# A change to a kernel

A Trainium2 kernel in raw Bass. Each change is traced through the code before it is run; then its result is given, and at the end why.

## The inputs

From the reference program:

~~~python
kernel_name = 'mk_lm_tower_d1_tok_ids1024_r4_2e9097'
~~~

The reference program's inputs, by name, type and shape:

~~~text
x: int32 [8, 512]
L0_tok_freqs: float32 [18]
L0_tok_W: float32 [256, 36]
L0_tok_b: float32 [256]
L0_tok_pad_embed: float32 [256]
L0_attn_w_qkv: float32 [768, 256]
L0_attn_w_out: float32 [256, 256]
L0_ffn_W_fc: float32 [1024, 256]
L0_ffn_ln_w: float32 [1024]
L0_ffn_ln_b: float32 [1024]
L0_ffn_W_proj: float32 [256, 1024]
~~~

## The kernel

This version passes the check below. Parts that the changes do not touch are left out, as marked.

~~~python
import concourse.bass as bass
from concourse import mybir
from contextlib import ExitStack
F32 = mybir.dt.float32
BF16 = mybir.dt.bfloat16
F16 = mybir.dt.float16
I32 = mybir.dt.int32
ALU = mybir.AluOpType
ACT = mybir.ActivationFunctionType
AX = mybir.AxisListType
P = 128
NSEQ, TILES = 8, 4
SEQ = TILES * P
D, HID = 256, 1024
HEADS, HD = 16, 16
GROUPS, GH = 4, 4
KD = D // P
HC = HID // P
NFREQ = 18
FEAT = 2 * NFREQ + 2
NT = NSEQ * TILES
TICKS = 11
SLOTS = 6
ROWS = SLOTS * HD
MROWS = 3
LOOP = (2, 6)
LN_EPS = 1e-5
EPS = 1e-6
TWO_PI = 6.283185307179586
MAGIC = 1.5 * 2.0 ** 23
NEG = -1.0e30
PI_A = round(TWO_PI * 2 ** 9) / 2 ** 9
PI_B = round((TWO_PI - PI_A) * 2 ** 27) / 2 ** 27
PI_C = TWO_PI - PI_A - PI_B
MAX_CHUNKS = [(0, 0, 4), (1, 0, 2), (1, 2, 2)] + [(2, h, 1) for h in range(GH)] + [(3, h, 1) for h in range(GH)]
SCORE_CHUNKS = [(0, h, 1) for h in range(GH)] + [(1, h, 1) for h in range(GH)] + [(2, 0, 2), (2, 2, 2), (3, 0, 4)]
LAST_CHUNK = [3, 7, 9, 10]
P_OFF = [0, 4 * SEQ, 4 * SEQ + 4 * 384, 4 * SEQ + 4 * 384 + 4 * 256]
P_LEN = 4 * (512 + 384 + 256 + 128)
ZT_TICK = {0: 0, 1: 1, 2: 2, 3: 3, 5: 4, 6: 5, 7: 6, 8: 7}
BANK_ORDER = ([(0, n) for n in ("down0", "attn", "attnT0", "attnT1", "proj0", "proj1")]
              + [(1, n) for n in ("down1", "attn", "gamma", "xT0", "xT1")]
              + [(2, n) for n in ("attn", "bias")]
              + [(3, n) for n in ("zT0", "zT1", "zT2", "zT3", "attn", "zT4", "zT5", "zT6", "zT7")])
def within(s, lo, hi):
    return lo <= s <= hi if isinstance(s, int) else lo < hi
def at_most(n, most):
    return min(n, most) if isinstance(n, int) else n
def bank_present(s, g, name):
    if name in ("gamma", "bias"):
        return s == 0
    if name == "attn":
        return (1 <= s <= NSEQ) if g == 0 else (0 <= s < NSEQ)
    if name.startswith("down"):
        return 2 <= s <= NSEQ + 1
    return 1 <= s <= NSEQ
def bank_use(s, g, name):
    at = s if isinstance(s, int) else LOOP[0]
    n = sum(bank_present(x, gg, nm) for x in range(at) for gg, nm in BANK_ORDER)
    n += sum(bank_present(at, gg, nm) for gg, nm in BANK_ORDER[:BANK_ORDER.index((g, name))])
    if isinstance(s, int):
        return n
    each = sum(bank_present(LOOP[0], gg, nm) for gg, nm in BANK_ORDER)
    return s * each + (n - LOOP[0] * each)
def score_fill(s, g):
    if isinstance(s, int):
        return TICKS * min(max(4 * s + g, 0), NT) + 2 * TILES * min(max(s - 1 + (g > 2), 0), NSEQ)
    return (TICKS * 4 + 2 * TILES) * s + (TICKS * g + 2 * TILES * (-1 + (g > 2)))
def score_fill_at(s, g):
    return score_fill(s, g) + (2 * TILES if g == 2 and within(s, 1, NSEQ) else 0)
def layer_program(nc, x, freqs, tokw, tokb, tokpad, wqkv, wout, wfc, wproj, lnw, lnw_row, lnb,
                  rope_cos, rope_sin, ident_d, ident_d_b, tri_d, out):
    with ExitStack() as ctx:
        def sb(name, shape, dt):
            return ctx.enter_context(nc.sbuf_tensor(name, shape, dt))
        def pb(name):
            return ctx.enter_context(nc.psum_tensor(name, [P, 512], F32))
        def sem(name):
            return ctx.enter_context(nc.semaphore(name))
        feat_scr = nc.dram_tensor("feat_scr", [NSEQ, TILES, FEAT, P], F32, kind="Internal").ap()
        part_scr = nc.dram_tensor("part_scr", [NSEQ, 3, 4, P, SEQ], BF16, kind="Internal").ap()
        v_scr = nc.dram_tensor("v_scr", [NSEQ, P, TILES, HEADS, 2 * HD], F32, kind="Internal").ap()
        resid = sb("resid", [P, NSEQ, TILES, D], F32)
# ... lines 84 to 88 left out
        parts = [sb(f"parts{i}", [P, 4, SEQ], BF16) for i in range(3)]
# ... lines 90 to 97 left out
        w_tok = sb("w_tok", [P, D], F32)
        feat_cur = sb("feat_cur", [P, 2, P], F32)
        cos_t = sb("cos_t", [P, TILES, 2, 64], F32)
        sin_t = sb("sin_t", [P, TILES, 2, 64], F32)
        ident = sb("ident", [P, P], F32)
        ident_b = sb("ident_b", [P, P], BF16)
        tri = sb("tri", [P, P], BF16)
        xn = sb("xn", [P, D], F32)
        xn_t = sb("xn_t", [P, D], F32)
# ... lines 107 to 109 left out
        rest = sb("rest", [P, 512], F32)
# ... lines 111 to 123 left out
        st1, mv1, ve1, rs1 = sb("st1", [P, 6], F32), sb("mv1", [P, 2], F32), sb("ve1", [P, 1], F32), sb("rs1", [P, 1], F32)
# ... lines 125 to 144 left out
        pv_bank = pb("pv_bank")
        tile_bank = pb("tile_bank")
        qk_bank = pb("qk_bank")
# ... lines 148 to 152 left out
        dve_passed, pe_passed, pool_passed, sp_passed = sem("dve_passed"), sem("pe_passed"), sem("pool_passed"), sem("sp_passed")
        down_ready, prologue_set = sem("down_ready"), sem("prologue_set")
        feat_in = [sem(f"feat_in{g}") for g in range(4)]
        embedded, resid_kept, ln1_hop = sem("embedded"), sem("resid_kept"), sem("ln1_hop")
        ln1_var, ln1_rstd, ln1_done = sem("ln1_var"), sem("ln1_rstd"), sem("ln1_done")
        xnT_ps, xnT_sb, qk_ps, v_ps, v_kept = sem("xnT_ps"), sem("xnT_sb"), sem("qk_ps"), sem("v_ps"), sem("v_kept")
        rope_terms, rope_done, qkT_ps = sem("rope_terms"), sem("rope_done"), sem("qkT_ps")
        part_a, rest_done, part_b, part_c = sem("part_a"), sem("rest_done"), sem("part_b"), sem("part_c")
# ... lines 161 to 164 left out
        max_split, maxT_ps, maxT_sb = sem("max_split"), sem("maxT_ps"), sem("maxT_sb")
# ... lines 166 to 174 left out
        def wait(eng, s, n):
            if not isinstance(n, int) or n > 0:
                eng.wait_ge(s, n)
        def apart(eng, passed):
            eng.sem_inc(passed, 1)
        def walk(eng, step):
            for s in range(-2, LOOP[0]):
                for g in range(4):
                    step(s, g)
            with eng.Fori(LOOP[0], LOOP[1]) as s:
                for g in range(4):
                    step(s, g)
            for s in range(LOOP[1], NSEQ + 2):
                for g in range(4):
                    step(s, g)
        def max_group(s, g, lead):
            return (s, g + lead) if g + lead < 4 else (s + 1, g + lead - 4)
        block = ctx.enter_context(nc.Block())
        @block.sync
        def _(sp):
            sp.dma_start(xi[:, :], x).then_inc(x_in, 16)
            sp.dma_start(freq_sb[:, :], freqs).then_inc(x_in, 16)
            sp.dma_start(ident[:, :], ident_d).then_inc(w3_in, 16)
            sp.wait_ge(prologue_set, 1)
            sp.dma_start(w_tok[0:2 * NFREQ, :], tokw).then_inc(w3_in, 16)
            sp.dma_start(w_tok[2 * NFREQ:2 * NFREQ + 1, :], tokb).then_inc(w3_in, 16)
            sp.dma_start(w_tok[2 * NFREQ + 1:FEAT, :], tokpad).then_inc(w3_in, 16)
            sp.dma_start(ident_b[:, :], ident_d_b).then_inc(w3_in, 16)
            sp.dma_start(tri[:, :], tri_d).then_inc(w3_in, 16)
            sp.wait_ge(featT_sb, NT // 4)
            sp.wait_ge(thresholds, 1)
            sp.dma_start(feat_scr.rearrange("s t f p -> f (s t) p"),
                         feat_t.rearrange("f (j p) -> f j p", p=P)).then_inc(feat_out, 16)
            sp.wait_ge(feat_out, 16)
            def step(s, g):
                T = 4 * s + g
                if within(s, -2, NSEQ - 3):
                    wait(sp, embedded, T + 7)
                    sp.dma_start(feat_cur[0:FEAT, g % 2, :], feat_scr[s + 2, g]).then_inc(feat_in[g], 16)
                if g == 0 and within(s, -1, NSEQ - 2):
                    sp.wait_ge(part_c, 4 * (s + 2))
                    for i in range(3):
                        sp.dma_start(part_scr[s + 1, i].rearrange("c r t -> r c t"), parts[i][:, :, :]).then_inc(parts_out, 16)
                    sp.dma_start(v_scr[s + 1], v_stage[:, :, :, :]).then_inc(parts_out, 16)
                q, r = (s, 3) if g == 0 else (s + 1, g - 1)
                if within(q, 0, NSEQ - 1):
                    sp.wait_ge(parts_out, 64 * (q + 1))
                    apart(sp, sp_passed)
                    if within(q, 1, NSEQ):
                        sp.wait_ge(score_full, score_fill(s, g))
                    half = slice((r % 2) * 64, (r % 2) * 64 + 64)
                    for side, pack in ((0, q_pack), (2, k_pack)):
                        src = part_scr[q, :, side + r // 2, half, :].rearrange("i (d h) t -> i d (h t)", h=GH)
                        if side == 0:
                            views = [(0, 48, src[0:3]), (48, 80, src[0:2]), (80, 96, src[0:1])]
                        else:
                            views = [(0, 48, src[0:1].broadcast_to([3, HD, GH * SEQ])),
                                     (48, 80, src[1:2].broadcast_to([2, HD, GH * SEQ])), (80, 96, src[2:3])]
                        for a, b, view in views:
                            sp.dma_start(pack[a:b, r, :], view).then_inc(packs_in[r], 16)
                mq, mr = max_group(s, g, 1)
                if within(mq, 0, NSEQ - 1):
                    sp.wait_ge(maxT_sb, T + 2)
                    sp.dma_start(q_pack[ROWS:ROWS + MROWS, mr, :], max_rows[:, :]).then_inc(rows_in[mr], 16)
                if within(q, 0, NSEQ - 1):
                    if within(q, 1, NSEQ):
                        sp.wait_ge(pv_done, 4 * T)
                    sp.dma_start(v_cur[:, r, :, :, :], v_scr[q, :, :, r * GH:(r + 1) * GH, :]).then_inc(v_in[r], 16)
                if g < 2 and within(s, 2, NSEQ + 1):
                    sp.wait_ge(bank_read, bank_use(s, g, f"down{g}") + 1)
                    sp.dma_start(out[s - 2, 2 * g:2 * g + 2].rearrange("t p d -> p t d"), out_sb[:, g, :, :]).then_inc(stored[g], 16)
            walk(sp, step)
            for i in range(2):
                sp.wait_ge(stored[i], 16 * NSEQ)
        @block.gpsimd
        def _(pool):
            pool.memset(m_half[:, :], -0.5).then_inc(consts_set, 1)
            pool.memset(ones[:, :], 1.0).then_inc(consts_set, 1)
            pool.wait_ge(consts_set, 2)
            def pow_half(dst, src, var, rstd, n):
                pool.wait_ge(var, n)
                pool.tensor_tensor(dst, src, m_half[:, 0:dst.shape[1]], ALU.pow).then_inc(rstd, 1)
            def diagonal(s, g, kt, T):
                pool.wait_ge(score_read, score_fill_at(s, g) + LAST_CHUNK[kt] + 1)
                apart(pool, pool_passed)
                n = P * (TILES - kt)
                v = probs[:, P_OFF[kt]:P_OFF[kt] + GH * n].rearrange("p (h q) -> p h q", h=GH)[:, :, 0:P]
                pool.affine_select(out=v, in_=v, compare_op=ALU.is_ge, fill=0.0, base=0,
                                   pattern=[[0, GH], [1, P]], channel_multiplier=-1).then_inc(diag_done, 1)
            def step(s, g):
                T = 4 * s + g
                n = T + 9
                tile, score = within(s, -2, NSEQ - 3), within(s, 0, NSEQ - 1)
                if within(s if g else s - 1, 0, NSEQ - 1):
                    ps_, pg = (s, g - 1) if g else (s - 1, 3)
                    diagonal(ps_, pg, 3, T - 1)
                if g == 1 and within(s, 1, NSEQ):
                    pow_half(rs2[:, :], ve2[:, :], ln2_var, ln2_rstd, s)
                if g == 2 and within(s, 1, NSEQ):
                    pow_half(rs3[:, :], ve3[:, :], ln3_var, ln3_rstd, s)
                if tile:
                    pow_half(rs1[:, :], ve1[:, :], ln1_var, ln1_rstd, n)
                if score:
                    diagonal(s, g, 0, T)
                if tile:
                    pool.wait_ge(rope_terms, n)
                    wait(pool, qkT_ps, n - 1)
                    pool.tensor_tensor(roped[:, :], rope_a[:, :], rope_b[:, :], ALU.add).then_inc(rope_done, 1)
                if score:
                    diagonal(s, g, 1, T)
                if g == 1 and within(s, 1, NSEQ):
                    pool.wait_ge(ln2_done, 4 * s)
                    if isinstance(s, int) and s == 1:
                        pool.wait_ge(bank_read, bank_use(0, 2, "bias") + 1)
                    r4 = resid[:, s - 1, :, :]
                    pool.tensor_tensor(r4, r4, bias_row[:, :].unsqueeze(1).broadcast_to([P, TILES, D]), ALU.add).then_inc(biased, 1)
                if score:
                    diagonal(s, g, 2, T)
                if tile:
                    pool.wait_ge(part_b, n)
                    pool.tensor_tensor(parts[2][:, :, g * P:(g + 1) * P], rest[:, :].rearrange("p (c t) -> p c t", c=4),
                                       parts[1][:, :, g * P:(g + 1) * P], ALU.subtract).then_inc(part_c, 1)
            walk(pool, step)
        @block.scalar
        def _(act):
            act.dma_start(w_qkv[:, :, :], wqkv.rearrange("(c p) n -> p c n", p=P)).then_inc(weights_in, 16)
# ... lines 301 to 314 left out
            def exp_chunk(s, g, i, T):
                kt, h, nh = SCORE_CHUNKS[i]
                n = P * (TILES - kt)
                fill = score_fill_at(s, g) + i
                act.wait_ge(score_full, fill + 1)
                if i in (0, 4, 8, 10):
                    wait(act, pv_done, 4 * (T - 1) + kt + 1)
                a = P_OFF[kt] + h * n
                act.activation(probs[:, a:a + nh * n], score_bank[(g + i) % 2][:, 0:nh * n], ACT.Exp).then_inc(score_read, 1)
            def step(s, g):
                T = 4 * s + g
                n = T + 9
                tile, score, outp = within(s, -2, NSEQ - 3), within(s, 0, NSEQ - 1), within(s, 1, NSEQ)
                mq, mr = max_group(s, g, 1)
                if g == 2 and outp:
                    for b in range(2 * TILES):
                        fill = score_fill(s, g) + b
                        act.wait_ge(score_full, fill + 1)
                        act.activation(gelu[:, b // 2, (b % 2) * 512:(b % 2) * 512 + 512],
                                       score_bank[b % 2][:, :], ACT.Gelu).then_inc(score_read, 1)
                for t in range(TICKS):
                    if score:
                        exp_chunk(s, g, t, T)
                    if t == 1 and within(mq, 0, NSEQ - 1):
                        act.wait_ge(maxT_ps, T + 2)
                        if within(mq if mr else mq - 1, 0, NSEQ):
                            act.wait_ge(rows_in[(mr - 1) % 4], 16 * ((mq if mr else mq - 1) + 1))
                        act.activation(max_rows[:, :], qk_bank[0:3 * GH * TILES, 0:P // 2].bitcast(BF16), ACT.Copy).then_inc(maxT_sb, 1)
                    if t == 2 and tile:
                        act.wait_ge(embedded, n)
                        act.activation(resid[:, s + 2, g, :], tile_bank[:, 0:D], ACT.Copy).then_inc(resid_kept, 1)
                    if t == 3 and within(s if g else s - 1, 0, NSEQ - 1):
                        act.wait_ge(pv_done, 4 * T)
                        act.activation(o_sb[:, :], pv_bank[:, :], ACT.Copy).then_inc(o_kept, 1)
                    if t == 4 and tile:
                        act.wait_ge(xnT_ps, n)
                        act.activation(xn_t[:, :], tile_bank[:, D:2 * D], ACT.Copy).then_inc(xnT_sb, 1)
                    if g == 0 and t in (6, 7) and outp:
                        act.wait_ge(bank_full, bank_use(s, g, f"attnT{t - 6}") + 1)
                        act.activation(attn_t[:, t - 6, :], out_bank[:, :], ACT.Copy).then_inc(bank_read, 1)
                    if g == 1 and t in (6, 8) and outp:
                        i = (t - 6) // 2
                        act.wait_ge(bank_full, bank_use(s, g, f"xT{i}") + 1)
                        act.activation(x_hi[:, 2 * i:2 * i + 2, :, :].rearrange("p a c n -> p (a c n)"), out_bank[:, :], ACT.Copy).then_inc(x_hi_done, 1)
                    if t == 7 and tile:
                        act.wait_ge(v_ps, n)
                        if g == 0:
                            wait(act, parts_out, 64 * (s + 2))
                        act.activation(v_stage[:, g, :, 0:HD], tile_bank[:, 0:D].rearrange("p (h e) -> p h e", e=HD), ACT.Copy).then_inc(v_kept, 1)
                    if g == 3 and t in ZT_TICK and outp:
                        c = ZT_TICK[t]
                        act.wait_ge(bank_full, bank_use(s, g, f"zT{c}") + 1)
                        wait(act, y_lo_done, HC * (s - 1) + c)
                        act.activation(y_sb[:, :], out_bank[:, :], ACT.Copy, scale=lnw_s[:, c:c + 1]).then_inc(bank_read, 1)
                    if t == 9 and tile:
                        act.wait_ge(qkT_ps, n)
                        act.activation(parts[0][:, :, g * P:(g + 1) * P], tile_bank[:, :].rearrange("p (c t) -> p c t", c=4), ACT.Copy).then_inc(part_a, 1)
            walk(act, step)
        @block.vector
        def _(dve):
            def hop(sm, n, instruction):
                instruction.then_inc(sm, 1)
                dve.wait_ge(sm, n)
            def maximum_chunk(s, g, i, T):
                block_, h, nh = MAX_CHUNKS[i]
                n = P * (block_ + 1)
                use = TICKS * (T + 2) + i
                dve.wait_ge(max_full, use + 1)
                dve.tensor_reduce(out=neg_max[:, h:h + nh, block_], in_=max_bank[(g + i) % 2][:, 0:nh * n].rearrange("p (h k) -> p h k", h=nh),
                                  axis=AX.X, op=ALU.max, negate=True).then_inc(max_read, 1)
            def step(s, g):
                T = 4 * s + g
                n = T + 9
                tile, outp = within(s, -2, NSEQ - 3), within(s, 1, NSEQ)
                if within(s if g else s - 1, -2, NSEQ - 3):
                    m = n - 1
                    pg = (g - 1) % 4
                    dve.wait_ge(part_a, m)
                    wait(dve, part_c, m - 1)
                    hop(rest_done, m, dve.tensor_tensor(rest[:, :].rearrange("p (c t) -> p c t", c=4), tile_bank[:, :].rearrange("p (c t) -> p c t", c=4),
                                                        parts[0][:, :, pg * P:(pg + 1) * P], ALU.subtract))
                    dve.tensor_copy(parts[1][:, :, pg * P:(pg + 1) * P], rest[:, :].rearrange("p (c t) -> p c t", c=4)).then_inc(part_b, 1)
                mq, mr = max_group(s, g, 1)
                if within(mq, 0, NSEQ - 1):
                    k = 3 * (T + 1)
                    dve.wait_ge(max_read, TICKS * (T + 2))
                    wait(dve, maxT_ps, T + 1)
                    hop(max_hop, k + 1, dve.tensor_copy(max_parts[:, 0, :, :], neg_max[:, :, :]))
                    hop(max_hop, k + 2, dve.tensor_tensor(max_rest[:, :, :], neg_max[:, :, :], max_parts[:, 0, :, :], ALU.subtract))
                    hop(max_hop, k + 3, dve.tensor_copy(max_parts[:, 1, :, :], max_rest[:, :, :]))
                    dve.tensor_tensor(max_parts[:, 2, :, :], max_rest[:, :, :], max_parts[:, 1, :, :], ALU.subtract).then_inc(max_split, 1)
                xq, _ = max_group(s, g, 2)
                maxi = within(xq, 0, NSEQ - 1)
                start = 0
                if g == 2 and outp:
# ... lines 410 to 425 left out
                for t in range(TICKS):
                    if maxi and start + t < TICKS:
                        maximum_chunk(s, g, start + t, T)
                    if t == 2 and tile:
                        dve.wait_ge(resid_kept, n)
                        k = 2 * (n - 1)
                        apart(dve, dve_passed)
                        hop(ln1_hop, k + 1, dve.bn_stats(st1[:, :], resid[:, s + 2, g, :]))
                        apart(dve, dve_passed)
                        hop(ln1_hop, k + 2, dve.bn_aggr(mv1[:, :], st1[:, :]))
                        dve.tensor_scalar(ve1[:, :], mv1[:, 1:2], LN_EPS, None, ALU.add).then_inc(ln1_var, 1)
                    if g == 0 and t == 0 and within(s, 2, NSEQ + 1) or g == 1 and t == 1 and within(s, 2, NSEQ + 1):
                        dve.wait_ge(bank_full, bank_use(s, g, f"down{g}") + 1)
                        dve.wait_ge(biased, s - 1)
                        if within(s, 3, NSEQ + 2):
                            dve.wait_ge(stored[g], 16 * (s - 2))
                        dve.scalar_tensor_tensor(out_sb[:, g, :, :], out_bank[:, :].rearrange("p (t d) -> p t d", t=2), w_max[:, :],
                                                 resid[:, s - 2, 2 * g:2 * g + 2, :], ALU.mult, ALU.add).then_inc(bank_read, 1)
                    if t == 3 and tile:
                        dve.wait_ge(ln1_rstd, n)
                        wait(dve, xnT_ps, n - 1)
                        dve.tensor_scalar(xn[:, :], resid[:, s + 2, g, :], mv1[:, 0:1], rs1[:, :], ALU.subtract, ALU.mult).then_inc(ln1_done, 1)
                    if t == 5 and within(s if g else s - 1, 0, NSEQ - 1):
                        pg = (g - 1) % 4
                        dve.wait_ge(bank_full, bank_use(s, g, "attn") + 1)
# ... lines 451 to 478 left out
                        dve.wait_ge(x_hi_done, 2 * (s - 1) + i + 1)
                        dve.tensor_tensor(x_lo[:, 2 * i:2 * i + 2, :, :].rearrange("p a c n -> p (a c n)"), out_bank[:, :],
                                          x_hi[:, 2 * i:2 * i + 2, :, :].rearrange("p a c n -> p (a c n)"), ALU.subtract).then_inc(bank_read, 1)
                    if t == 6 and tile:
                        dve.wait_ge(qk_ps, n)
                        wait(dve, rope_done, n - 1)
                        if isinstance(n, int) and n == 1:
# ... lines 486 to 525 left out
            def angles():
                k = [0]
                def th(instruction):
                    k[0] += 1
                    hop(trig_hop, k[0], instruction)
                A, t1, kk, kh, kl, rr = trig
                dve.wait_ge(x_in, 32)
                th(dve.tensor_copy(xf[:, :], xi[:, :]))
                dve.tensor_scalar(feat[:, :, 2 * NFREQ], xf[:, :], 0.5, None, ALU.is_gt)
                dve.tensor_scalar(feat[:, :, 2 * NFREQ + 1], xf[:, :], 0.5, None, ALU.is_lt)
                th(dve.tensor_scalar(x2pi[:, :], xf[:, :], 1.0, TWO_PI, ALU.max, ALU.mult))
                th(dve.tensor_tensor(A, x2pi[:, :].unsqueeze(2).broadcast_to([P, NT, NFREQ]),
                                     freq_sb[:, :].unsqueeze(1).broadcast_to([P, NT, NFREQ]), ALU.mult))
                th(dve.tensor_scalar(t1, A, 1.0 / TWO_PI, None, ALU.mult))
                th(dve.tensor_scalar(kk, t1, MAGIC, MAGIC, ALU.add, ALU.subtract))
                th(dve.tensor_scalar(kh, kk, MAGIC * 2048, MAGIC * 2048, ALU.add, ALU.subtract))
                th(dve.tensor_tensor(kl, kk, kh, ALU.subtract))
                th(dve.scalar_tensor_tensor(rr, kh, -PI_A, A, ALU.mult, ALU.add))
                th(dve.scalar_tensor_tensor(A, kl, -PI_A, rr, ALU.mult, ALU.add))
                th(dve.scalar_tensor_tensor(rr, kh, -PI_B, A, ALU.mult, ALU.add))
                th(dve.scalar_tensor_tensor(A, kl, -PI_B, rr, ALU.mult, ALU.add))
                th(dve.scalar_tensor_tensor(rr, kk, -PI_C, A, ALU.mult, ALU.add))
                th(dve.tensor_scalar(t1, rr, 1.0 / TWO_PI, None, ALU.mult))
                th(dve.tensor_scalar(kk, t1, MAGIC, MAGIC, ALU.add, ALU.subtract))
                th(dve.scalar_tensor_tensor(t1, kk, -TWO_PI, rr, ALU.mult, ALU.add))
                dve.tensor_scalar(A, t1, 3.1415925, -3.1415925, ALU.min, ALU.max).then_inc(trig_ready, 1)
                dve.scalar_tensor_tensor(rr, t1, -1.0, t1, ALU.mult, ALU.max).then_inc(trig_ready, 1)
                dve.wait_ge(sines, 2)
                f36 = feat[:, :, 0:2 * NFREQ]
                dve.tensor_tensor(f36, f36, feat[:, :, 2 * NFREQ].unsqueeze(2).broadcast_to([P, NT, 2 * NFREQ]), ALU.mult).then_inc(feat_ready, 1)
# ... lines 556 to 558 left out
            dve.memset(k_pack[ROWS:ROWS + MROWS, :, :], 1.0)
            dve.memset(v_stage[:, :, :, HD:2 * HD], 1.0).then_inc(thresholds, 1)
            angles()
            walk(dve, step)
        @block.tensor
        def _(pe):
            pe.wait_ge(w3_in, 16 * 6)
# ... lines 566 to 571 left out
            def bank(s, g, name):
                use = bank_use(s, g, name)
                wait(pe, bank_read, use)
                return use
            def maximum_chunk(s, g, i, T):
                block_, h, nh = MAX_CHUNKS[i]
                q, r = max_group(s, g, 2)
                n = P * (block_ + 1)
                use = TICKS * (T + 2) + i
                if i == 0:
                    pe.wait_ge(packs_in[r], 96 * (q + 1))
                    pe.wait_ge(thresholds, 2)
                wait(pe, max_read, use - 1)
                dst = max_bank[(g + i) % 2]
                for j in range(nh):
                    o = (h + j) * SEQ
                    pe.matmul(dst[:, j * n:(j + 1) * n], q_pack[0:ROWS, r, o + block_ * P:o + (block_ + 1) * P],
                              k_pack[0:ROWS, r, o:o + n], start=True, stop=False)
                    last = pe.matmul(dst[:, (j + 1) * n - P:(j + 1) * n], ident_b[:, :], tri[:, :], start=False, stop=True)
                last.then_inc(max_full, 1)
            def score_chunk(s, g, i, T):
                kt, h, nh = SCORE_CHUNKS[i]
                n = P * (TILES - kt)
                if i == 0:
                    pe.wait_ge(rows_in[g], 16 * (s + 1))
                wait(pe, score_read, score_fill_at(s, g) + i - 1)
                dst = score_bank[(g + i) % 2]
                for j in range(nh):
                    o = (h + j) * SEQ + kt * P
                    last = pe.matmul(dst[:, j * n:(j + 1) * n], k_pack[:, g, o:o + P], q_pack[:, g, o:o + n], start=True, stop=True)
                last.then_inc(score_full, 1)
            def values(s, g, kt, T):
                pe.wait_ge(diag_done, 4 * T + kt + 1)
                if kt == 0:
                    pe.wait_ge(v_in[g], 16 * (s + 1))
                    wait(pe, o_kept, T)
                n = P * (TILES - kt)
                for h in range(GH):
                    last = pe.matmul(pv_bank[32 * h:32 * h + 32, kt * P:SEQ], v_cur[:, g, kt, h, :],
                                     probs[:, P_OFF[kt] + h * n:P_OFF[kt] + (h + 1) * n], start=(kt == 0), stop=(kt == 3))
                last.then_inc(pv_done, 1)
# ... lines 613 to 625 left out
            def down_pair(s, g):
                use = bank(s, g, f"down{g}")
                pe.wait_ge(y_lo_done, HC * (s - 1))
                for j in range(2):
                    u = 2 * g + j
                    k = 0
                    for c in range(HC):
                        for y_part in (y_hi, y_lo):
                            last = pe.matmul(out_bank[:, j * D:(j + 1) * D], y_part[:, c, u * P:(u + 1) * P], w_down[:, c, :], start=(k == 0), stop=(k == 2 * HC - 1))
                            k += 1
                last.then_inc(bank_full, 1)
            def step(s, g):
                T = 4 * s + g
                n = T + 9
                tile, score, outp = within(s, -2, NSEQ - 3), within(s, 0, NSEQ - 1), within(s, 1, NSEQ)
                mq, mr = max_group(s, g, 1)
                xq, _ = max_group(s, g, 2)
                maxi = within(xq, 0, NSEQ - 1)
                ps_, pg = (s, g - 1) if g else (s - 1, 3)
                before = within(ps_, 0, NSEQ - 1)
# ... lines 646 to 652 left out
                for t in range(TICKS):
# ... lines 654 to 660 left out
                        values(ps_, pg, 3, T - 1)
                    if g == 0 and t == 0 and within(s, 2, NSEQ + 1) or g == 1 and t == 1 and within(s, 2, NSEQ + 1):
                        down_pair(s, g)
                    if t == 1 and within(mq, 0, NSEQ - 1):
                        pe.wait_ge(max_split, T + 2)
                        wait(pe, rope_terms, at_most(T + 8, NT))
                        apart(pe, pe_passed)
                        pe.transpose(qk_bank[0:3 * GH * TILES, 0:P // 2].bitcast(BF16), max_parts[:, :, :, :].rearrange("p a h t -> p (a h t)"), ident_b[:, :]).then_inc(maxT_ps, 1)
                    if t == 1 and tile:
                        pe.wait_ge(feat_in[g], 16 * (s + 3))
                        wait(pe, rest_done, n - 1)
                        pe.matmul(tile_bank[:, 0:D], feat_cur[:, g % 2, :], w_tok[:, :], start=True, stop=True).then_inc(embedded, 1)
                    if t == 4 and tile:
                        pe.wait_ge(ln1_done, n)
                        for c in range(KD):
                            last = pe.transpose(tile_bank[:, D + c * P:D + (c + 1) * P], xn[:, c * P:(c + 1) * P], ident[:, :])
                        last.then_inc(xnT_ps, 1)
                    if t == 4 and before:
                        pe.wait_ge(o_kept, T)
                        bank(s, g, "attn")
                        for u in range(TILES):
                            last = pe.transpose(out_bank[:, u * P:(u + 1) * P], o_sb[:, u * P:(u + 1) * P], ident[:, :])
                        last.then_inc(bank_full, 1)
                    if t == 6 and tile:
                        pe.wait_ge(xnT_sb, n)
                        if isinstance(n, int) and n == 1:
                            pe.wait_ge(weights_in, 16 * 9)
                        if within(mq, 0, NSEQ - 1):
                            pe.wait_ge(maxT_sb, T + 2)
                        for c in range(KD):
                            last = pe.matmul(qk_bank[:, :], xn_t[:, c * P:(c + 1) * P], w_qkv[:, c, 0:2 * D], start=(c == 0), stop=(c == KD - 1))
                        last.then_inc(qk_ps, 1)
                    if t == 7 and tile:
                        for c in range(KD):
                            last = pe.matmul(tile_bank[:, 0:D], xn_t[:, c * P:(c + 1) * P], w_qkv[:, c, 2 * D:3 * D], start=(c == 0), stop=(c == KD - 1))
                        last.then_inc(v_ps, 1)
# ... lines 697 to 728 left out
                        for u in range(TILES):
                            last = pe.transpose(out_bank[:, u * P:(u + 1) * P], gelu[:, u, c * P:(c + 1) * P], ident[:, :])
                        last.then_inc(bank_full, 1)
                    if t == 9 and tile:
                        pe.wait_ge(rope_done, n)
                        pe.wait_ge(v_kept, n)
                        for c in range(4):
# ... lines 736 to 745 left out
                    for c in range(HC):
                        last = pe.matmul(out_bank[:, 0:D], lnb_wide[:, c, :], wproj_f[:, c, :], start=(c == 0), stop=(c == HC - 1))
                    last.then_inc(bank_full, 1)
            walk(pe, step)
INPUTS = ["x", "freqs", "tokw", "tokb", "tokpad", "wqkv", "wout", "wfc", "wproj", "lnw", "lnw_row", "lnb",
          "rope_cos", "rope_sin", "ident", "ident_b", "tri"]
def kernel(x, L0_tok_freqs, L0_tok_W, L0_tok_b, L0_tok_pad_embed, L0_attn_w_qkv, L0_attn_w_out,
# ... lines 753 to 767 left out
    def table(a, b):
        one = np.repeat(np.concatenate([a, b], axis=1), GH, axis=1)
        both = np.stack([one / np.float32(HD ** 0.5), one], axis=1)
        return lay(both.reshape(TILES, P, 2, 64).transpose(1, 0, 2, 3))
# ... lines 772 to 779 left out
    args = [nc.dram_tensor(f"in_{k}", arrays[k].shape, mybir.dt.from_np(arrays[k].dtype), kind="ExternalInput").ap() for k in INPUTS]
    out = nc.dram_tensor("out", (NSEQ, TILES, P, D), F32, kind="ExternalOutput").ap()
# ... lines 782 to 785 left out
~~~

## The check

Each version is built for the chip and then run in the instruction-level simulator with its race detector on. The run must end, and the outputs must be finite and agree with the reference within bounds. A version can fail by a data race, a semaphore race, a deadlock, NaN or inf, wrong values, a read of memory that it has not written, or a refusal by the build. The simulator fills memory that was never written with NaN and refuses most reads of bytes that still belong to an earlier tile.

## Change 1, to the kernel above

~~~diff
--- before.py
+++ after.py
@@ -23,7 +23,7 @@
 SLOTS = 6
 ROWS = SLOTS * HD
 MROWS = 3
-LOOP = (2, 6)
+LOOP = (2, 5)
 LN_EPS = 1e-5
 EPS = 1e-6
 TWO_PI = 6.283185307179586
@@ -44,6 +44,8 @@
               + [(3, n) for n in ("zT0", "zT1", "zT2", "zT3", "attn", "zT4", "zT5", "zT6", "zT7")])
 def within(s, lo, hi):
     return lo <= s <= hi if isinstance(s, int) else lo < hi
+def early(s):
+    return isinstance(s, int) and s < 0
 def at_most(n, most):
     return min(n, most) if isinstance(n, int) else n
 def bank_present(s, g, name):
@@ -187,7 +189,9 @@
             for s in range(LOOP[1], NSEQ + 2):
                 for g in range(4):
                     step(s, g)
-        def max_group(s, g, lead):
+        def embed_bank(s, g):
+            return pv_bank if early(s if g else s - 1) else qk_bank
+        def ahead(s, g, lead):
             return (s, g + lead) if g + lead < 4 else (s + 1, g + lead - 4)
         block = ctx.enter_context(nc.Block())
         @block.sync
@@ -208,9 +212,10 @@
             sp.wait_ge(feat_out, 16)
             def step(s, g):
                 T = 4 * s + g
-                if within(s, -2, NSEQ - 3):
-                    wait(sp, embedded, T + 7)
-                    sp.dma_start(feat_cur[0:FEAT, g % 2, :], feat_scr[s + 2, g]).then_inc(feat_in[g], 16)
+                fs, fg = ahead(s, g, 2)
+                if within(fs, -2, NSEQ - 3):
+                    sp.wait_ge(embedded, T + 9)
+                    sp.dma_start(feat_cur[0:FEAT, g % 2, :], feat_scr[fs + 2, fg]).then_inc(feat_in[fg], 16)
                 if g == 0 and within(s, -1, NSEQ - 2):
                     sp.wait_ge(part_c, 4 * (s + 2))
                     for i in range(3):
@@ -232,7 +237,7 @@
                                      (48, 80, src[1:2].broadcast_to([2, HD, GH * SEQ])), (80, 96, src[2:3])]
                         for a, b, view in views:
                             sp.dma_start(pack[a:b, r, :], view).then_inc(packs_in[r], 16)
-                mq, mr = max_group(s, g, 1)
+                mq, mr = ahead(s, g, 1)
                 if within(mq, 0, NSEQ - 1):
                     sp.wait_ge(maxT_sb, T + 2)
                     sp.dma_start(q_pack[ROWS:ROWS + MROWS, mr, :], max_rows[:, :]).then_inc(rows_in[mr], 16)
@@ -243,6 +248,8 @@
                 if g < 2 and within(s, 2, NSEQ + 1):
                     sp.wait_ge(bank_read, bank_use(s, g, f"down{g}") + 1)
                     sp.dma_start(out[s - 2, 2 * g:2 * g + 2].rearrange("t p d -> p t d"), out_sb[:, g, :, :]).then_inc(stored[g], 16)
+            for i in range(2):
+                sp.dma_start(feat_cur[0:FEAT, i, :], feat_scr[0, i]).then_inc(feat_in[i], 16)
             walk(sp, step)
             for i in range(2):
                 sp.wait_ge(stored[i], 16 * NSEQ)
@@ -265,6 +272,7 @@
                 T = 4 * s + g
                 n = T + 9
                 tile, score = within(s, -2, NSEQ - 3), within(s, 0, NSEQ - 1)
+                nxt = within(ahead(s, g, 1)[0], -2, NSEQ - 3)
                 if within(s if g else s - 1, 0, NSEQ - 1):
                     ps_, pg = (s, g - 1) if g else (s - 1, 3)
                     diagonal(ps_, pg, 3, T - 1)
@@ -272,14 +280,16 @@
                     pow_half(rs2[:, :], ve2[:, :], ln2_var, ln2_rstd, s)
                 if g == 2 and within(s, 1, NSEQ):
                     pow_half(rs3[:, :], ve3[:, :], ln3_var, ln3_rstd, s)
-                if tile:
-                    pow_half(rs1[:, :], ve1[:, :], ln1_var, ln1_rstd, n)
+                if early(s) and nxt:
+                    pow_half(rs1[:, :], ve1[:, :], ln1_var, ln1_rstd, n + 1)
                 if score:
                     diagonal(s, g, 0, T)
                 if tile:
                     pool.wait_ge(rope_terms, n)
                     wait(pool, qkT_ps, n - 1)
                     pool.tensor_tensor(roped[:, :], rope_a[:, :], rope_b[:, :], ALU.add).then_inc(rope_done, 1)
+                if not early(s) and nxt:
+                    pow_half(rs1[:, :], ve1[:, :], ln1_var, ln1_rstd, n + 1)
                 if score:
                     diagonal(s, g, 1, T)
                 if g == 1 and within(s, 1, NSEQ):
@@ -288,12 +298,13 @@
                         pool.wait_ge(bank_read, bank_use(0, 2, "bias") + 1)
                     r4 = resid[:, s - 1, :, :]
                     pool.tensor_tensor(r4, r4, bias_row[:, :].unsqueeze(1).broadcast_to([P, TILES, D]), ALU.add).then_inc(biased, 1)
-                if score:
-                    diagonal(s, g, 2, T)
                 if tile:
                     pool.wait_ge(part_b, n)
                     pool.tensor_tensor(parts[2][:, :, g * P:(g + 1) * P], rest[:, :].rearrange("p (c t) -> p c t", c=4),
                                        parts[1][:, :, g * P:(g + 1) * P], ALU.subtract).then_inc(part_c, 1)
+                if score:
+                    diagonal(s, g, 2, T)
+            pow_half(rs1[:, :], ve1[:, :], ln1_var, ln1_rstd, 1)
             walk(pool, step)
         @block.scalar
         def _(act):
@@ -321,11 +332,15 @@
                     wait(act, pv_done, 4 * (T - 1) + kt + 1)
                 a = P_OFF[kt] + h * n
                 act.activation(probs[:, a:a + nh * n], score_bank[(g + i) % 2][:, 0:nh * n], ACT.Exp).then_inc(score_read, 1)
+            def keep_residual(s, g, n):
+                act.wait_ge(embedded, n)
+                act.activation(resid[:, s + 2, g, :], embed_bank(s, g)[:, 0:D], ACT.Copy).then_inc(resid_kept, 1)
             def step(s, g):
                 T = 4 * s + g
                 n = T + 9
                 tile, score, outp = within(s, -2, NSEQ - 3), within(s, 0, NSEQ - 1), within(s, 1, NSEQ)
-                mq, mr = max_group(s, g, 1)
+                nxt = within(ahead(s, g, 1)[0], -2, NSEQ - 3)
+                mq, mr = ahead(s, g, 1)
                 if g == 2 and outp:
                     for b in range(2 * TILES):
                         fill = score_fill(s, g) + b
@@ -335,20 +350,19 @@
                 for t in range(TICKS):
                     if score:
                         exp_chunk(s, g, t, T)
+                    if t == 1 and tile:
+                        act.wait_ge(xnT_ps, n)
+                        act.activation(xn_t[:, :], qk_bank[:, D:2 * D], ACT.Copy).then_inc(xnT_sb, 1)
                     if t == 1 and within(mq, 0, NSEQ - 1):
                         act.wait_ge(maxT_ps, T + 2)
                         if within(mq if mr else mq - 1, 0, NSEQ):
                             act.wait_ge(rows_in[(mr - 1) % 4], 16 * ((mq if mr else mq - 1) + 1))
                         act.activation(max_rows[:, :], qk_bank[0:3 * GH * TILES, 0:P // 2].bitcast(BF16), ACT.Copy).then_inc(maxT_sb, 1)
-                    if t == 2 and tile:
-                        act.wait_ge(embedded, n)
-                        act.activation(resid[:, s + 2, g, :], tile_bank[:, 0:D], ACT.Copy).then_inc(resid_kept, 1)
+                    if t == (2 if early(s) else 6) and nxt:
+                        keep_residual(*ahead(s, g, 1), n + 1)
                     if t == 3 and within(s if g else s - 1, 0, NSEQ - 1):
                         act.wait_ge(pv_done, 4 * T)
                         act.activation(o_sb[:, :], pv_bank[:, :], ACT.Copy).then_inc(o_kept, 1)
-                    if t == 4 and tile:
-                        act.wait_ge(xnT_ps, n)
-                        act.activation(xn_t[:, :], tile_bank[:, D:2 * D], ACT.Copy).then_inc(xnT_sb, 1)
                     if g == 0 and t in (6, 7) and outp:
                         act.wait_ge(bank_full, bank_use(s, g, f"attnT{t - 6}") + 1)
                         act.activation(attn_t[:, t - 6, :], out_bank[:, :], ACT.Copy).then_inc(bank_read, 1)
@@ -356,7 +370,7 @@
                         i = (t - 6) // 2
                         act.wait_ge(bank_full, bank_use(s, g, f"xT{i}") + 1)
                         act.activation(x_hi[:, 2 * i:2 * i + 2, :, :].rearrange("p a c n -> p (a c n)"), out_bank[:, :], ACT.Copy).then_inc(x_hi_done, 1)
-                    if t == 7 and tile:
+                    if t == 5 and tile:
                         act.wait_ge(v_ps, n)
                         if g == 0:
                             wait(act, parts_out, 64 * (s + 2))
@@ -366,9 +380,10 @@
                         act.wait_ge(bank_full, bank_use(s, g, f"zT{c}") + 1)
                         wait(act, y_lo_done, HC * (s - 1) + c)
                         act.activation(y_sb[:, :], out_bank[:, :], ACT.Copy, scale=lnw_s[:, c:c + 1]).then_inc(bank_read, 1)
-                    if t == 9 and tile:
+                    if t == 7 and tile:
                         act.wait_ge(qkT_ps, n)
                         act.activation(parts[0][:, :, g * P:(g + 1) * P], tile_bank[:, :].rearrange("p (c t) -> p c t", c=4), ACT.Copy).then_inc(part_a, 1)
+            keep_residual(-2, 0, 1)
             walk(act, step)
         @block.vector
         def _(dve):
@@ -382,19 +397,24 @@
                 dve.wait_ge(max_full, use + 1)
                 dve.tensor_reduce(out=neg_max[:, h:h + nh, block_], in_=max_bank[(g + i) % 2][:, 0:nh * n].rearrange("p (h k) -> p h k", h=nh),
                                   axis=AX.X, op=ALU.max, negate=True).then_inc(max_read, 1)
+            def norm1_variance(s, g, n):
+                dve.wait_ge(resid_kept, n)
+                k = 2 * (n - 1)
+                apart(dve, dve_passed)
+                hop(ln1_hop, k + 1, dve.bn_stats(st1[:, :], resid[:, s + 2, g, :]))
+                apart(dve, dve_passed)
+                hop(ln1_hop, k + 2, dve.bn_aggr(mv1[:, :], st1[:, :]))
+                dve.tensor_scalar(ve1[:, :], mv1[:, 1:2], LN_EPS, None, ALU.add).then_inc(ln1_var, 1)
+            def norm1(s, g, n):
+                dve.wait_ge(ln1_rstd, n)
+                wait(dve, xnT_ps, n - 1)
+                dve.tensor_scalar(xn[:, :], resid[:, s + 2, g, :], mv1[:, 0:1], rs1[:, :], ALU.subtract, ALU.mult).then_inc(ln1_done, 1)
             def step(s, g):
                 T = 4 * s + g
                 n = T + 9
                 tile, outp = within(s, -2, NSEQ - 3), within(s, 1, NSEQ)
-                if within(s if g else s - 1, -2, NSEQ - 3):
-                    m = n - 1
-                    pg = (g - 1) % 4
-                    dve.wait_ge(part_a, m)
-                    wait(dve, part_c, m - 1)
-                    hop(rest_done, m, dve.tensor_tensor(rest[:, :].rearrange("p (c t) -> p c t", c=4), tile_bank[:, :].rearrange("p (c t) -> p c t", c=4),
-                                                        parts[0][:, :, pg * P:(pg + 1) * P], ALU.subtract))
-                    dve.tensor_copy(parts[1][:, :, pg * P:(pg + 1) * P], rest[:, :].rearrange("p (c t) -> p c t", c=4)).then_inc(part_b, 1)
-                mq, mr = max_group(s, g, 1)
+                nxt = within(ahead(s, g, 1)[0], -2, NSEQ - 3)
+                mq, mr = ahead(s, g, 1)
                 if within(mq, 0, NSEQ - 1):
                     k = 3 * (T + 1)
                     dve.wait_ge(max_read, TICKS * (T + 2))
@@ -403,7 +423,7 @@
                     hop(max_hop, k + 2, dve.tensor_tensor(max_rest[:, :, :], neg_max[:, :, :], max_parts[:, 0, :, :], ALU.subtract))
                     hop(max_hop, k + 3, dve.tensor_copy(max_parts[:, 1, :, :], max_rest[:, :, :]))
                     dve.tensor_tensor(max_parts[:, 2, :, :], max_rest[:, :, :], max_parts[:, 1, :, :], ALU.subtract).then_inc(max_split, 1)
-                xq, _ = max_group(s, g, 2)
+                xq, _ = ahead(s, g, 2)
                 maxi = within(xq, 0, NSEQ - 1)
                 start = 0
                 if g == 2 and outp:
@@ -426,14 +446,8 @@
                 for t in range(TICKS):
                     if maxi and start + t < TICKS:
                         maximum_chunk(s, g, start + t, T)
-                    if t == 2 and tile:
-                        dve.wait_ge(resid_kept, n)
-                        k = 2 * (n - 1)
-                        apart(dve, dve_passed)
-                        hop(ln1_hop, k + 1, dve.bn_stats(st1[:, :], resid[:, s + 2, g, :]))
-                        apart(dve, dve_passed)
-                        hop(ln1_hop, k + 2, dve.bn_aggr(mv1[:, :], st1[:, :]))
-                        dve.tensor_scalar(ve1[:, :], mv1[:, 1:2], LN_EPS, None, ALU.add).then_inc(ln1_var, 1)
+                    if t == (2 if early(s) else 7) and nxt:
+                        norm1_variance(*ahead(s, g, 1), n + 1)
                     if g == 0 and t == 0 and within(s, 2, NSEQ + 1) or g == 1 and t == 1 and within(s, 2, NSEQ + 1):
                         dve.wait_ge(bank_full, bank_use(s, g, f"down{g}") + 1)
                         dve.wait_ge(biased, s - 1)
@@ -441,10 +455,14 @@
                             dve.wait_ge(stored[g], 16 * (s - 2))
                         dve.scalar_tensor_tensor(out_sb[:, g, :, :], out_bank[:, :].rearrange("p (t d) -> p t d", t=2), w_max[:, :],
                                                  resid[:, s - 2, 2 * g:2 * g + 2, :], ALU.mult, ALU.add).then_inc(bank_read, 1)
-                    if t == 3 and tile:
-                        dve.wait_ge(ln1_rstd, n)
-                        wait(dve, xnT_ps, n - 1)
-                        dve.tensor_scalar(xn[:, :], resid[:, s + 2, g, :], mv1[:, 0:1], rs1[:, :], ALU.subtract, ALU.mult).then_inc(ln1_done, 1)
+                    if t == (5 if early(s) else 9) and nxt:
+                        norm1(*ahead(s, g, 1), n + 1)
+                    if t == 8 and tile:
+                        dve.wait_ge(part_a, n)
+                        wait(dve, part_c, n - 1)
+                        hop(rest_done, n, dve.tensor_tensor(rest[:, :].rearrange("p (c t) -> p c t", c=4), tile_bank[:, :].rearrange("p (c t) -> p c t", c=4),
+                                                            parts[0][:, :, g * P:(g + 1) * P], ALU.subtract))
+                        dve.tensor_copy(parts[1][:, :, g * P:(g + 1) * P], rest[:, :].rearrange("p (c t) -> p c t", c=4)).then_inc(part_b, 1)
                     if t == 5 and within(s if g else s - 1, 0, NSEQ - 1):
                         pg = (g - 1) % 4
                         dve.wait_ge(bank_full, bank_use(s, g, "attn") + 1)
@@ -479,7 +497,7 @@
                         dve.wait_ge(x_hi_done, 2 * (s - 1) + i + 1)
                         dve.tensor_tensor(x_lo[:, 2 * i:2 * i + 2, :, :].rearrange("p a c n -> p (a c n)"), out_bank[:, :],
                                           x_hi[:, 2 * i:2 * i + 2, :, :].rearrange("p a c n -> p (a c n)"), ALU.subtract).then_inc(bank_read, 1)
-                    if t == 6 and tile:
+                    if t == 4 and tile:
                         dve.wait_ge(qk_ps, n)
                         wait(dve, rope_done, n - 1)
                         if isinstance(n, int) and n == 1:
@@ -559,6 +577,8 @@
             dve.memset(k_pack[ROWS:ROWS + MROWS, :, :], 1.0)
             dve.memset(v_stage[:, :, :, HD:2 * HD], 1.0).then_inc(thresholds, 1)
             angles()
+            norm1_variance(-2, 0, 1)
+            norm1(-2, 0, 1)
             walk(dve, step)
         @block.tensor
         def _(pe):
@@ -575,7 +595,7 @@
                 return use
             def maximum_chunk(s, g, i, T):
                 block_, h, nh = MAX_CHUNKS[i]
-                q, r = max_group(s, g, 2)
+                q, r = ahead(s, g, 2)
                 n = P * (block_ + 1)
                 use = TICKS * (T + 2) + i
                 if i == 0:
@@ -634,12 +654,20 @@
                             last = pe.matmul(out_bank[:, j * D:(j + 1) * D], y_part[:, c, u * P:(u + 1) * P], w_down[:, c, :], start=(k == 0), stop=(k == 2 * HC - 1))
                             k += 1
                 last.then_inc(bank_full, 1)
+            def embed(s, g, n):
+                pe.wait_ge(feat_in[g], 16 * (s + 3))
+                if embed_bank(s, g) is qk_bank:
+                    pe.wait_ge(rope_terms, n - 1)
+                else:
+                    wait(pe, resid_kept, n - 1)
+                pe.matmul(embed_bank(s, g)[:, 0:D], feat_cur[:, g % 2, :], w_tok[:, :], start=True, stop=True).then_inc(embedded, 1)
             def step(s, g):
                 T = 4 * s + g
                 n = T + 9
                 tile, score, outp = within(s, -2, NSEQ - 3), within(s, 0, NSEQ - 1), within(s, 1, NSEQ)
-                mq, mr = max_group(s, g, 1)
-                xq, _ = max_group(s, g, 2)
+                nxt = within(ahead(s, g, 1)[0], -2, NSEQ - 3)
+                mq, mr = ahead(s, g, 1)
+                xq, _ = ahead(s, g, 2)
                 maxi = within(xq, 0, NSEQ - 1)
                 ps_, pg = (s, g - 1) if g else (s - 1, 3)
                 before = within(ps_, 0, NSEQ - 1)
@@ -661,27 +689,26 @@
                         values(ps_, pg, 3, T - 1)
                     if g == 0 and t == 0 and within(s, 2, NSEQ + 1) or g == 1 and t == 1 and within(s, 2, NSEQ + 1):
                         down_pair(s, g)
+                    if t == 1 and tile:
+                        pe.wait_ge(ln1_done, n)
+                        wait(pe, rope_terms, n - 1)
+                        for c in range(KD):
+                            last = pe.transpose(qk_bank[:, D + c * P:D + (c + 1) * P], xn[:, c * P:(c + 1) * P], ident[:, :])
+                        last.then_inc(xnT_ps, 1)
                     if t == 1 and within(mq, 0, NSEQ - 1):
                         pe.wait_ge(max_split, T + 2)
                         wait(pe, rope_terms, at_most(T + 8, NT))
                         apart(pe, pe_passed)
                         pe.transpose(qk_bank[0:3 * GH * TILES, 0:P // 2].bitcast(BF16), max_parts[:, :, :, :].rearrange("p a h t -> p (a h t)"), ident_b[:, :]).then_inc(maxT_ps, 1)
-                    if t == 1 and tile:
-                        pe.wait_ge(feat_in[g], 16 * (s + 3))
-                        wait(pe, rest_done, n - 1)
-                        pe.matmul(tile_bank[:, 0:D], feat_cur[:, g % 2, :], w_tok[:, :], start=True, stop=True).then_inc(embedded, 1)
-                    if t == 4 and tile:
-                        pe.wait_ge(ln1_done, n)
-                        for c in range(KD):
-                            last = pe.transpose(tile_bank[:, D + c * P:D + (c + 1) * P], xn[:, c * P:(c + 1) * P], ident[:, :])
-                        last.then_inc(xnT_ps, 1)
+                    if t == (1 if early(s) else 6) and nxt:
+                        embed(*ahead(s, g, 1), n + 1)
                     if t == 4 and before:
                         pe.wait_ge(o_kept, T)
                         bank(s, g, "attn")
                         for u in range(TILES):
                             last = pe.transpose(out_bank[:, u * P:(u + 1) * P], o_sb[:, u * P:(u + 1) * P], ident[:, :])
                         last.then_inc(bank_full, 1)
-                    if t == 6 and tile:
+                    if t == 3 and tile:
                         pe.wait_ge(xnT_sb, n)
                         if isinstance(n, int) and n == 1:
                             pe.wait_ge(weights_in, 16 * 9)
@@ -690,7 +717,8 @@
                         for c in range(KD):
                             last = pe.matmul(qk_bank[:, :], xn_t[:, c * P:(c + 1) * P], w_qkv[:, c, 0:2 * D], start=(c == 0), stop=(c == KD - 1))
                         last.then_inc(qk_ps, 1)
-                    if t == 7 and tile:
+                    if t == 4 and tile:
+                        wait(pe, rest_done, n - 1)
                         for c in range(KD):
                             last = pe.matmul(tile_bank[:, 0:D], xn_t[:, c * P:(c + 1) * P], w_qkv[:, c, 2 * D:3 * D], start=(c == 0), stop=(c == KD - 1))
                         last.then_inc(v_ps, 1)
@@ -729,7 +757,7 @@
                         for u in range(TILES):
                             last = pe.transpose(out_bank[:, u * P:(u + 1) * P], gelu[:, u, c * P:(c + 1) * P], ident[:, :])
                         last.then_inc(bank_full, 1)
-                    if t == 9 and tile:
+                    if t == 7 and tile:
                         pe.wait_ge(rope_done, n)
                         pe.wait_ge(v_kept, n)
                         for c in range(4):
@@ -746,6 +774,7 @@
                     for c in range(HC):
                         last = pe.matmul(out_bank[:, 0:D], lnb_wide[:, c, :], wproj_f[:, c, :], start=(c == 0), stop=(c == HC - 1))
                     last.then_inc(bank_full, 1)
+            embed(-2, 0, 1)
             walk(pe, step)
 INPUTS = ["x", "freqs", "tokw", "tokb", "tokpad", "wqkv", "wout", "wfc", "wproj", "lnw", "lnw_row", "lnb",
           "rope_cos", "rope_sin", "ident", "ident_b", "tri"]
~~~

### Trace

1. Hunks in order.
- `LOOP` becomes (2, 5); `early` is added; `max_group` becomes `ahead`; `embed_bank` picks `pv_bank` or `qk_bank`.
- sync: `feat_cur` loads run two tiles ahead, with two preloads; touches `feat_in`, `embedded`.
- gpsimd: the `rs1` power moves to tile n+1 with one call before the walk; `diagonal(…, 2, …)` moves behind `part_c`.
- scalar: `keep_residual` reads `embed_bank` one tile ahead; the `xn_t` copy moves to t=1 and reads `qk_bank[:, D:2 * D]`; `v_stage` moves to t=5, `parts[0]` to t=7.
- vector: norm 1 runs a tile ahead; `rest` moves to t=8 of its own step; rope moves to t=4.
- tensor: the `xn` transposes go to `qk_bank` at t=1, ahead of the `max_parts` transpose; `embed` is added; qk moves to t=3, v to t=4 with a `rest_done` wait, qkT to t=7.

2. Loop bound. With symbolic s, `within` returns `lo < hi`, so `nxt` is true in the loop. The last trip is now s=4; at g=3 `ahead` gives s=5, and 5 ≤ NSEQ-3 = 5. At integer s=5, g=3 it gives 6, so `nxt` is false. The bound fits exactly.

3. Feature slots. The preloads put tiles 0 and 1 in slots 0 and 1, each raising its `feat_in` to 16; `embed(-2, 0, 1)` waits `16 * (s + 3)` = 16. At (-2,0), T=-8, so sync waits `embedded` ≥ 1 and loads tile 2 into slot 0, which tile 0 used. At (2,0), T=8: `embedded` ≥ 17, so tile index 16 has been read before index 18 overwrites slot 0. At the end, (5,1) has `fs`=5, `fg`=3, the last tile, behind `embedded` ≥ 30. The preloads follow `sp.wait_ge(feat_out, 16)`, so `feat_scr` has landed.

4. `embed_bank` across the switch. Tiles with s<0 and tile (0,0) use `pv_bank`; tile (0,1) on uses `qk_bank`. Could `values(0,0,0)` write `pv_bank` while tile (0,0), n=9, is still read? That copy is on ACT in step (-1,3) at t=2. `values` needs `diag_done`, which needs `score_read` from exps of step (0,0), later on ACT. The Trainium skill's PSUM page calls the ScalarE queue strict FIFO, so the later exp's completion covers the copy. Between early embeds, `wait(pe, resid_kept, n - 1)` closes the overwrite.

5. Embedding into `qk_bank`. Step (2,0): T=8, n=17. At t=6 PE runs `embed` for n=18 after `pe.wait_ge(rope_terms, n - 1)` with value 17, so the rope reads of tile 17 are finished if that count marks their end (the rope lines are partly left out). ACT copies it at t=6 and raises `resid_kept` to 18. The next step's transposes wait `ln1_done` ≥ 18; `norm1_variance` waited `resid_kept` ≥ 18 before that. So PE does not enter the bank during the residual copy.

6. Norm operands. Before the walk, DVE computes variance 1, Pool the power 1, DVE norm 1; PE and ACT supply `embedded` 1 and `resid_kept` 1. `mv1` for n+1 is written behind DVE's wait for `resid_kept` n+1; that follows `embedded` n+1, which PE raises after its wait for `ln1_done` n, the end of norm n. `rs1` for n+1 is written after `ln1_var` n+1, which follows norm n. `xn` waits `xnT_ps` n-1 of its own call. Each is ordered.

7. `tile_bank`. v for n waits `rest_done` n-1, and `rest` follows `part_a`, so both readers of the previous qkT are finished. qkT at t=7 waits `v_kept` n. `rest` n waits `part_a` n, and `part_c` n-1 for Pool's read of `rest`. This bank has one user at a time.

8. Deadlock around one step. PE t=3 needs `xnT_sb` (ACT t=1); DVE t=4 needs `qk_ps`; Pool adds on `rope_terms`; PE t=6 needs `rope_terms`; ACT t=6 needs `embedded`; DVE t=7 needs `resid_kept`; Pool's power comes before diagonal 1; PE t=7 needs `rope_done`; ACT t=7, then DVE t=8, then Pool's `part_c`, then diagonal 2. That diagonal already needed exp chunk 9. The exact place of `values(…, 2, …)` on PE is left out; the printed lines show no cycle.

9. `qk_bank` at t=1, with `tile` and `mq` both valid. PE issues:
`pe.transpose(qk_bank[:, D + c * P:D + (c + 1) * P], …)` then `last.then_inc(xnT_ps, 1)`;
then `pe.wait_ge(max_split, T + 2)`, `wait(pe, rope_terms, at_most(T + 8, NT))`, `apart(pe, pe_passed)`, and a transpose into `qk_bank[0:3 * GH * TILES, 0:P // 2]`, partitions 0–47, first 64 fp32 columns.
ACT, once `xnT_ps` ≥ n, reads `qk_bank[:, D:2 * D]`, 128 partitions, columns 256–511. Is that read ordered before the second PE write?

10. Test with step (2,0): T=8, n=17. `max_split` ≥ 10 comes from DVE at the head of its step, behind `max_read` and `maxT_ps`; none waits on this ACT copy. `rope_terms` ≥ 16 is the previous tile. `apart` only raises `pe_passed` on PE itself. The ACT signal is `xnT_sb` = 17, which PE first awaits at t=3, after the max transpose. So nothing orders the two. The first such step is (-1,3), T=-1, n=8: `max_split` ≥ 1, `rope_terms` ≥ 7, again no `xnT_sb`.

11. Do disjoint columns excuse it? `qk_bank` is [P, 512] F32, 2 KiB, one bank. The skill's PSUM page states that a TensorE write and a ScalarE read of one bank and quadrant at once raise `PSUM_COLLISION`, disjoint columns included. Quadrants 0 and 1 are shared. In the old code the `xn` transposes lay in `tile_bank`, a different bank from the max transpose, so the pair could not meet.

12. How likely is the overlap in time? The ACT copy becomes ready on the same `xnT_ps` increment after which PE goes straight to the max transpose. When `max_split` is already up, only a semaphore increment separates them. The step repeats for dozens of tiles.

13. Weighing: bytes and counts elsewhere close, and no cycle appears. The fault left is the unordered PE write and ACT read in the `qk_bank` bank at t=1. The forecast is a PSUM bank conflict, reported as a data race; a schedule that always lets ACT finish first, or a detector keyed on bytes alone, would be the escape.

Verdict before the run: it fails with a data race (chance of passing: 20 in 100).

### Result

The version failed with a data race.

~~~text
PsumBankConflict: PSUM bank conflict (core 0): Activation READ(qk_bank) and the earlier PE WRITE(qk_bank) both use PSUM bank 6, partitions 0-31, and nothing orders them: the earlier instruction is PE instruction #157 and engine Activation is only synchronized with PE instructions through #156.
Prior Instruction I-5363 :  PE Matmult out=[dt.bfloat16@qk_bank_set:[[1024, 48], [1, 128]]] in=[dt.bfloat16@ident_b_set:[[128, 128], [1, 128]], dt.bfloat16@max_parts_set:[[48, 128], [1, 48]]] start_tensor_calc=True stop_tensor_calc=True is_transpose=True tile_size=(128, 64) tile_position=(0, 0)  update:S[maxT_ps]++1
Current Instruction I-1304 : ACT Activation wait:S[xnT_ps]>=8 out=[dt.float32@xn_t_set:[[256, 128], [1, 256]]] in=[dt.float32@qk_bank_set+256:[[512, 128], [1, 256]], 0, 1, 0] func=ActivationFunctionType.Copy  update:S[xnT_sb]++1
~~~

## Trying a fix

Step 10 found this: at (-1,3), n = 8, Activation waits `xnT_ps` >= 8 and reads bank 6 from column 256, while PE #157 is the 48-partition `max_parts` transpose. PE needs `xnT_sb` >= n before that transpose; its t == 3 wait comes too late.

~~~diff
--- before.py
+++ after.py
@@ -697,4 +697,6 @@
                         last.then_inc(xnT_ps, 1)
                     if t == 1 and within(mq, 0, NSEQ - 1):
+                        if tile:
+                            pe.wait_ge(xnT_sb, n)
                         pe.wait_ge(max_split, T + 2)
                         wait(pe, rope_terms, at_most(T + 8, NT))
~~~

The increment comes with the finished `xn_t` copy, so the transpose now follows that read. ACT's copy needs only `xnT_ps`, raised just before, and exp chunks 0 and 1, whose scores PE likely issues earlier in the left-out lines; if not, a deadlock follows. The count n is already awaited at t == 3. Where `tile` is false no such copy runs. A second fault hidden behind the first remains the larger risk. Chance of passing: 82 in 100.

The patched version passed the check.

The pass confirms that one PE wait removes the conflict and that no deadlock follows in the simulator; the patched version was not run on a chip. It cures the fault, giving up the overlap of the `max_parts` transpose with ACT's `xn_t` copy. The forecast guessed at left-out score lines, and its "needs only" omits chunk 0's `pv_done` wait and, queued before the copy on ACT, the Gelu fills at `g == 2` and the `zT0` copy at `g == 3`.

## Why change 1 failed

Between two engines, PSUM order is owed by bank and quadrant, not by bytes: the Trainium skill's PSUM page states that a TensorE write and a ScalarE read of one bank and quadrant at once raise `PSUM_COLLISION`, disjoint columns included. Before the change, `tile_bank` held the `xn` transposes, apart from the `max_parts` transpose in `qk_bank`. A chip would be at risk; whether the two accesses overlap there in time is not run.

The trace in hindsight. Steps 9 to 11 decided it and hold. The result settles step 13's doubt about "a detector keyed on bytes alone": the check goes by bank and partitions. The message names missing synchronization, not an overlap in time, so it does not bear out step 13's other escape, a schedule that lets ACT finish first. Step 12's closeness in time remains a judgement, not run. Steps 5 and 8 leaned on left-out rope lines and the place of `values(…, 2, …)`; the patched version keeps those parts, and its pass supports them in the simulator only.

To carry over. When a change moves one PE output into a PSUM bank that another PE output already uses, check that each output's reader on another engine is ordered with the other output's write, by a wait or a chain of waits, wherever they share a bank and quadrant, even where the columns are disjoint.
